# A change to a kernel

A Trainium2 kernel in raw Bass. Each change is traced through the code before it is run; then its result is given, and at the end why.

## The inputs

The reference program's inputs, by name, type and shape:

~~~text
L0_attn_hidden_states: float32 [8, 256, 256]
L0_attn_Wq: float32 [2048, 256]
L0_attn_Wk: float32 [2048, 256]
L0_attn_Wv: float32 [2048, 256]
L0_attn_Wg: float32 [2048, 256]
L0_attn_Wo: float32 [256, 2048]
L0_attn_Ws1: float32 [16, 256]
L0_attn_Ws2: float32 [1024, 16]
L0_attn_bs2: float32 [1024]
L0_attn_g_norm_weight: float32 [128]
L0_ffn_gate_W_packed: int32 [2048, 128]
L0_ffn_gate_scales: float32 [2048, 8]
L0_ffn_up_W_packed: int32 [2048, 128]
L0_ffn_up_scales: float32 [2048, 8]
L0_ffn_down_W_packed: int32 [256, 1024]
L0_ffn_down_scales: float32 [256, 64]
~~~

## The kernel

This version passes the check below. Parts that the changes do not touch are left out, as marked.

~~~python
from contextlib import ExitStack
import numpy as np
import concourse.bass as bass
from concourse import mybir
F32 = mybir.dt.float32
F32R = mybir.dt.float32r
F16 = mybir.dt.float16
I32 = mybir.dt.int32
ALU = mybir.AluOpType
ACT = mybir.ActivationFunctionType
AX_X = mybir.AxisListType.X
P = 128
B, T, D = 8, 256, 256
H, DK, DV, M = 16, 128, 128, 64
RANK = 16
MLP = 2048
HP = H // 2
BP = B // 2
TOK = 2 * T
KT = D // P
NT = TOK // P
NF = MLP // HP
EPS = 1e-5
CLAMP = 32.0
SCALE = DK ** -0.5
GELU_A, GELU_C = 0.044715, 0.7978845608028654
STEPS = HP * BP
GROUP = 32
SLOT_K = 3 * GROUP
WARM = 24
W_VG, W_QK, W_GU, W_OD = range(4)
def build(nc, x, w_qkvg, w_packed, w_scaled, w_slot, w_slot1, g_norm, rope_tab, out):
    with ExitStack() as ctx:
        def sb(name, shape, dt=F32):
            return ctx.enter_context(nc.sbuf_tensor(name, shape, dt))
        def sem(name):
            return ctx.enter_context(nc.semaphore(name))
# ... lines 38 to 57 left out
        ident = sb("ident", [P, P])
        esT = [sb(f"esT{i}", [P, TOK]) for i in range(2)]
        enzT = [sb(f"enzT{i}", [P, TOK]) for i in range(2)]
        esJ = sb("esJ", [P, NT, P])
# ... lines 62 to 66 left out
        G = [sb(f"G{i}", [P, NT * 256]) for i in range(2)]
# ... lines 68 to 95 left out
        bank = [ctx.enter_context(nc.psum_tensor(f"bank{i}", [P, 512], F32)) for i in range(8)]
        pj = bank[0:4]
        sc = bank[4:6]
        rg = bank[6:8]
        x_in = [sem(f"x_in{i}") for i in range(BP)]
# ... lines 101 to 112 left out
        ogT_hi, ff_sq, ff_tanh, inter_hi = sem("ogT_hi"), sem("ff_sq"), sem("ff_tanh"), sem("inter_hi")
        swapped, es_ready, J_ready, w_hi = sem("swapped"), sem("es_ready"), sem("J_ready"), sem("w_hi")
        xh_done, h1_done, ws1_hi = sem("xh_done"), sem("h1_done"), sem("ws1_hi")
        A_diag, W_diag, G_ready, okz_done, mx_done = (
            sem("A_diag"), sem("W_diag"), sem("G_ready"), sem("okz_done"), sem("mx_done"))
# ... lines 118 to 124 left out
        code_step = sem("code_step")
        ws2_lo, h1_lo = sem("ws2_lo"), sem("h1_lo")
        bn_done, mv_done, var_done, xn_done, xl_done = (
            sem("bn_done"), sem("mv_done"), sem("var_done"), sem("xn_done"), sem("xl_done"))
# ... lines 129 to 144 left out
        def wait(eng, s, value):
            if not isinstance(value, int) or value > 0:
                eng.wait_ge(s, value)
        def tokens(bp, tile=None):
            return slice(bp * TOK, (bp + 1) * TOK) if tile is None else slice(
                bp * TOK + tile * P, bp * TOK + (tile + 1) * P)
        def last_bank(h, part):
            return (sc, rg)[part][h]
        def each_stage(eng, stage):
            for hp in range(HP):
                for bp in range(BP):
                    stage(hp, bp, hp == bp == 0, hp == HP - 1 and bp == BP - 1)
        def three(pe, dst, stat, mov, start, stop):
            pe.matmul(dst, stat[0], mov[0], start=start, stop=False)
            pe.matmul(dst, stat[0], mov[1], start=False, stop=False)
            return pe.matmul(dst, stat[1], mov[0], start=False, stop=stop)
# ... lines 161 to 163 left out
            def load_x(bp):
                sp.dma_start(acc[:, bp * NT:(bp + 1) * NT, :],
                             x_rows[:, bp * NT:(bp + 1) * NT, :]).then_inc(x_in[bp], 16)
# ... lines 167 to 196 left out
        def _(pe):
            def project_vg(n, bp, hp, i, free):
                if i == 0:
                    wait(pe, w_lo, 4 * hp + W_VG + 1)
                if free:
                    pe.wait_ge(ff_gelu if i % 2 == 0 else inter_done, 2 * (n - 1) + i // 2 + 1)
                for k in range(KT):
                    mm = three(pe, pj[i][:, :], [a[:, k, tokens(bp, i)] for a in xhl],
                               [w[:, k, :] for w in wvg], k == 0, k == KT - 1)
                mm.then_inc(vg_full, 1)
            def project_qk(n, bp, hp, i):
# ... lines 208 to 213 left out
                mm.then_inc(qk_full, 1)
            def mlp_up(st, bp, hp, i):
                if i == 0:
                    wait(pe, w_lo, 4 * hp + W_GU + 1)
                pe.wait_ge(cos_done, 4 * st + i + 1)
                col = (i % 2 * 2 + i // 2) * P
                for k in range(KT):
                    mm = three(pe, pj[i][:, :], [w[:, k, col:col + P] for w in wgu],
                               [a[:, k, tokens(bp)] for a in xhl], k == 0, k == KT - 1)
                mm.then_inc(ffn_full, 1)
            def slot_scores(n, bp, hp):
                if bp == 0:
                    pe.wait_ge(ws2_lo, 4 * hp + 4)
                pe.matmul(sc[0][:, :] if n is not None else rg[0][:, :],
                          ws2[:, :], h1[:, bp, :], start=True, stop=True).then_inc(S_full, 1)
            def slot_transpose(dst, src):
                for i in range(NT):
                    mm = pe.transpose(dst[:, i * P:(i + 1) * P], src[:, i * P:(i + 1) * P], ident[:, :])
                mm.then_inc(E_full, 1)
            def scores(st, bp, i, hp):
                h, b = i // 2, i % 2
                if b == 0:
                    pe.wait_ge(roped, 4 * st + 2 * h + 2)
                dst = sc[b]
                t0 = b * T
                pe.matmul(dst[:, 0:T], qkT[:, 2 * h + 1, t0:t0 + P], qkT[:, 2 * h, t0:t0 + T],
                          start=True, stop=True)
                pe.matmul(dst[:, T:T + P], qkT[:, 2 * h + 1, t0 + P:t0 + T], qkT[:, 2 * h, t0 + P:t0 + T],
                          start=True, stop=True).then_inc(A_full, 1)
# ... lines 243 to 254 left out
            def slot_rows(st):
                pe.wait_ge(okz_done, st + 1)
                pe.wait_ge(state_off, st + 1)
                dst = sc[1]
                for i in range(NT):
                    mm = pe.transpose(dst[:, i * P:(i + 1) * P], okz[:, i * P:(i + 1) * P], ident[:, :])
                mm.then_inc(K_full, 1)
            def slot_weights(st, bp):
                for i in range(NT):
                    t = slice(i * P, (i + 1) * P)
                    for h in range(2):
                        g = slice(h * M, (h + 1) * M)
                        mm = pe.matmul(sc[h][:, t], esT[bp % 2][g, t], qe[g, t], start=True, stop=True)
                mm.then_inc(W_full, 1)
            def slot_states(st, bp):
                pe.wait_ge(v_ready, 4 * st + 4)
                for b in range(2):
                    for h in range(2):
                        m = slice(h * M, (h + 1) * M)
                        mm = pe.matmul(sc[1][m, b * DV:(b + 1) * DV], esJ[:, 2 * b, m],
                                       vS[bp % 2][:, 2 * b, h * DV:(h + 1) * DV], start=True, stop=True)
                mm.then_inc(state_full, 1)
# ... lines 277 to 292 left out
            def gated_transpose(done):
                for h in range(2):
                    pe.wait_ge(og_done, 2 * done - 1 + h)
                    for i in range(NT):
                        mm = pe.transpose(rg[h][:, i * P:(i + 1) * P],
                                          og[:, i * 256 + h * DV:i * 256 + (h + 1) * DV], ident[:, :])
                    mm.then_inc(ogT_full, 1)
            def outputs(done, b, hp, free_okz):
# ... lines 301 to 307 left out
                for tt in range(2):
                    cols = slice((2 * b + tt) * P, (2 * b + tt + 1) * P)
                    for s in range(4):
                        src = ogT if s < 2 else inter
                        mm = three(pe, rg[1 - b][:, tt * D:(tt + 1) * D],
                                   [src[u][s % 2][:, cols] for u in range(2)],
# ... lines 314 to 322 left out
            def last_outputs(i, units):
                cols = slice(i * P, (i + 1) * P)
                for s in units:
                    src = ogT if s < 2 else inter
                    if s < 2:
                        pe.wait_ge(last_hi, 2 * s + i // 2 + 1)
# ... lines 329 to 333 left out
            def transpose_x(bp, k, dst):
                if bp < 2:
                    pe.wait_ge(xn_done, bp + 1)
                else:
                    pe.wait_ge(xn_act, bp - 1)
                for i in range(NT):
                    mm = pe.transpose(dst[:, i * P:(i + 1) * P], xn[bp][:, i, k::KT], ident[:, :])
                mm.then_inc(xT_full, 1)
            def x_split(n):
                pe.wait_ge(xh_done, n)
                pe.wait_ge(xl_done, n)
            def slot_inner(bp, dst):
                x_split(KT * (bp + 1))
                for k in range(KT):
                    mm = three(pe, dst[:, :], [w[:, k, :] for w in ws1_s],
                               [a[:, k, tokens(bp)] for a in xhl], k == 0, k == KT - 1)
                mm.then_inc(h1_full, 1)
            pe.wait_ge(ident_set, 1)
            for i in range(WARM):
                pe.matmul(pj[3][:, 0:P], ident[:, :], ident[:, :], start=True, stop=True)
            for k in range(KT):
                transpose_x(0, k, rg[k])
            for i in range(NT):
                for k in range(KT):
                    if i == 0:
                        x_split(k + 1)
                        pe.wait_ge(w_lo if k else vg0_lo, 1)
                    mm = three(pe, pj[i][:, :], [a[:, k, tokens(0, i)] for a in xhl],
                               [w[:, k, :] for w in wvg], k == 0, k == KT - 1)
                mm.then_inc(vg_full, 1)
            pe.wait_ge(ws1_lo, 1)
            slot_inner(0, rg[0])
            project_qk(0, 0, 0, 0)
            project_qk(0, 0, 0, 1)
            transpose_x(1, 0, rg[1])
            transpose_x(1, 1, sc[0])
            project_qk(0, 0, 0, 2)
            project_qk(0, 0, 0, 3)
            pe.wait_ge(h1_done, 2)
            pe.wait_ge(h1_lo, 1)
            slot_scores(None, 0, 0)
            slot_inner(1, sc[1])
            def stage(hp, bp, first, last):
                st = 4 * hp + bp
                nbp = (bp + 1) % BP
                nhp = hp + 1 if bp == BP - 1 else hp
                php = hp - 1 if bp == 0 else hp
                prep = st + 2 if st < 2 else None
                if first:
                    mlp_up(st, bp, hp, 0)
                    mlp_up(st, bp, hp, 1)
                for i in (0, 1):
                    if first and i == 1:
                        pe.wait_ge(h1_done, 4)
                        pe.wait_ge(h1_lo, 2)
                    if not first:
                        pe.wait_ge(W_diag, 2 * st - 1 + i)
                    scores(st, bp, i, hp)
                if first:
                    mlp_up(st, bp, hp, 2)
                else:
                    mlp_up(st, bp, hp, 0)
                    mlp_up(st, bp, hp, 1)
                for i in (2, 3):
                    pe.wait_ge(A_off, 4 * st + i - 1)
                    scores(st, bp, i, hp)
                if not first:
                    mlp_up(st, bp, hp, 2)
                mlp_up(st, bp, hp, 3)
                if first:
                    pe.wait_ge(es_ready, 1)
                    slot_transpose(rg[0], esT[0])
                if not first:
                    gated_transpose(st)
                if not last:
                    pe.wait_ge(A_off, 4 * st + 3)
                    slot_scores(st, nbp, nhp)
                if not last:
                    project_vg(st + 1, nbp, nhp, 0, True)
                if not last:
                    project_vg(st + 1, nbp, nhp, 1, True)
                if not first:
                    pe.wait_ge(ogT_hi, 2 * st - 1)
                    pe.wait_ge(ogT_lo, 2 * st - 1)
                slot_reads(st)
                slot_states(st, bp)
                if not first:
                    outputs(st, 0, php, None)
                if not last:
                    project_vg(st + 1, nbp, nhp, 2, True)
                if prep:
                    pe.wait_ge(clip_done, st + 2)
                    transpose_x(prep, 0, sc[0])
                slot_rows(st)
                if prep:
                    x_split(KT * prep + 1)
                    transpose_x(prep, 1, sc[0])
                if not first:
                    outputs(st, 1, php, st + 1)
                if not last:
                    project_vg(st + 1, nbp, nhp, 3, True)
                pe.wait_ge(p_ready, st + 1)
                if not first:
                    pe.wait_ge(acc_done, 2 * st - 1)
                for i in range(NT):
                    mm = pe.transpose(rg[1][:, i * P:(i + 1) * P], sm[:, i * P:(i + 1) * P], ident[:, :])
                mm.then_inc(pT_full, 1)
                if not last:
                    project_qk(st + 1, nbp, nhp, 0)
                if prep:
                    slot_inner(prep, sc[0])
                if not last:
                    project_qk(st + 1, nbp, nhp, 1)
                if not last:
                    project_qk(st + 1, nbp, nhp, 2)
                pe.wait_ge(qe_ready, st + 1)
                if not last:
                    pe.wait_ge(es_ready, st + 2)
                    slot_transpose(rg[1], esT[nbp % 2])
                    pe.wait_ge(clip_done, st + 2)
                if prep:
                    pe.wait_ge(h1_done, 2 * prep + 2)
                    pe.wait_ge(h1_lo, prep + 1)
                slot_weights(st, bp)
                carried(st, last)
                if last:
                    pe.wait_ge(inter_done, 2 * STEPS)
                    pe.wait_ge(inter_lo, 2 * STEPS)
                    last_outputs(0, (2, 3))
                    last_outputs(1, (2, 3))
                if not last:
                    project_qk(st + 1, nbp, nhp, 3)
                values(st, bp, 0)
                values(st, bp, 1)
            each_stage(pe, stage)
# ... lines 469 to 475 left out
        def _(act):
            def split_hi(hp, which):
                if which == W_VG:
                    wait(act, vg_full, 16 * hp)
                    act.wait_ge(raw_in, 16 * hp + 16)
                    dst, src = wvg[0][:, :, :], raw_k[:, :, 512:1024]
                elif which == W_QK:
                    wait(act, qk_full, 16 * hp)
                    act.wait_ge(raw_in, 16 * hp + 16)
                    dst, src = wqk[0][:, :, :], raw_k[:, :, 0:512]
                elif which == W_GU:
                    wait(act, ffn_full, 16 * hp)
                    act.wait_ge(mlp_w, 2 * hp + 2)
                    dst, src = wgu[0][:, :, :], mlp_raw
                else:
                    wait(act, out_full, 8 * hp)
                    act.wait_ge(out_w, hp + 1)
                    act.wait_ge(down_w, 2 * hp + 2)
                    dst, src = wod[0][:, :, :].rearrange("p s c -> p (s c)"), od_raw
                act.activation(dst, src, ACT.Copy).then_inc(w_hi, 1)
            def prepare_scales(hp):
                act.wait_ge(scaled_in, 16 * hp + 16)
                act.activation(scaled[:, 0:512], scaled[:, 0:512], ACT.Copy, scale=2.0 ** 14)
                act.activation(scaled[:, 512:768], scaled[:, 512:768], ACT.Copy, scale=2.0 ** 13).then_inc(scales_set, 1)
            def prepare_out(hp):
                act.wait_ge(w_lo, 4 * hp + W_QK + 1)
                act.activation(od_raw[:, 0:512], scaled[:, 768:1280], ACT.Copy, scale=gn[:, 0:1]).then_inc(out_w, 1)
            def split_slot(hp):
                wait(act, S_full, BP * hp)
                act.wait_ge(ws2_in, 16 * hp + 16)
                act.activation(ws2[:, :], ws2_raw[:, :], ACT.Copy).then_inc(ws2_hi, 1)
            def copy_v(n, par, i):
                act.wait_ge(vg_full, 4 * n + i + 1)
                if i == 0:
                    wait(act, o_full, 2 * (n - 1))
                act.activation(vS[par][:, i, :], pj[i][:, 0:256], ACT.Copy).then_inc(v_ready, 1)
                wait(act, G_ready, 4 * n + i - 1)
                act.activation(th[i % 2][:, :], pj[i][:, 256:512], ACT.Tanh, scale=0.5).then_inc(gtanh, 1)
            def swap_halves(n, i):
                act.wait_ge(qk_full, 4 * n + i + 1)
                wait(act, roped, 4 * n + i - 1)
                act.activation(xs[i % 2][0:64, :], pj[i][64:128, :], ACT.Copy)
                act.activation(xs[i % 2][64:128, :], pj[i][0:64, :], ACT.Copy).then_inc(swapped, 1)
            def slot_exp(n, par):
                act.wait_ge(clip_done, n + 1)
                act.activation(esT[par][:, :], esT[par][:, :], ACT.Exp).then_inc(es_ready, 1)
            def copy_J(n, src):
                act.wait_ge(E_full, n + 1)
                wait(act, ok_full, n)
                act.activation(esJ[:, :, :].rearrange("p n m -> p (n m)"), src, ACT.Copy).then_inc(J_ready, 1)
            def softmax_exp(st):
                act.wait_ge(mx_done, st + 1)
                wait(act, pT_full, st)
                wait(act, rs_done, st)
                src = sc[1]
                for g in range(8):
                    c = slice(g * M, (g + 1) * M)
                    ins = act.activation(sm[:, c], src[:, c], ACT.Exp, bias=mx[:, g:g + 1], accum_out=ssum[:, g:g + 1])
                ins.then_inc(p_ready, 1)
            def off_diagonal(st, i):
                act.wait_ge(A_diag, 4 * st + i + 1)
                act.activation(At[i][:, 1, :], sc[i % 2][:, P:2 * P], ACT.Copy, scale=SCALE).then_inc(A_off, 1)
            def copy_state(st):
                act.wait_ge(state_full, st + 1)
                act.activation(state[:, :, :].rearrange("p b d -> p (b d)"), sc[1][:, 0:2 * DV],
                               ACT.Copy).then_inc(state_off, 1)
            def square_o(st, h):
# ... lines 543 to 548 left out
            def gated_hi(done, h):
                act.wait_ge(ogT_full, 2 * (done - 1) + h + 1)
                wait(act, out_full, 2 * (done - 1))
                act.activation(ogT[0][h][:, :], rg[h][:, :], ACT.Copy).then_inc(ogT_hi, 1)
            def gate_square(st, e):
                act.wait_ge(ffn_full, 4 * st + 2 * e + 1)
                wait(act, inter_done, 2 * (st - 1) + e + 1)
                act.activation(ffa[e][:, :], pj[2 * e][:, :], ACT.Square,
                               scale=GELU_A ** 0.5).then_inc(ff_sq, 1)
            def gate_tanh(st, e):
                act.wait_ge(ff_arg, 2 * st + e + 1)
                act.activation(ffb[e][:, :], ffb[e][:, :], ACT.Tanh, scale=GELU_C).then_inc(ff_tanh, 1)
            def hidden_hi(st, e):
                act.wait_ge(inter_done, 2 * st + e + 1)
                wait(act, out_full, 2 * st)
                act.activation(inter[0][e][:, :], ffb[e][:, :], ACT.Copy).then_inc(inter_hi, 1)
            def x_hi(bp, k, src):
                act.wait_ge(xT_full, KT * bp + k + 1)
                act.activation(xh[:, k, tokens(bp)], src[:, :], ACT.Copy).then_inc(xh_done, 1)
            def x_scale_act(bp):
                act.wait_ge(xnb_done, bp - 1)
                if bp == 3:
                    act.wait_ge(xT_full, KT * bp)
                for i in range(NT):
                    ins = act.activation(xn[bp][:, i, :], acc[:, bp * NT + i, :], ACT.Identity,
                                         bias=xnb[:, i:i + 1], scale=xrs[:, i:i + 1])
                ins.then_inc(xn_act, 1)
            def inner_copy(bp, src):
                act.wait_ge(h1_full, bp + 1)
                for g in range(2):
                    rows = slice(g * GROUP, g * GROUP + RANK)
                    act.activation(h1[rows, bp, :], src[rows, :], ACT.Copy).then_inc(h1_done, 1)
            act.wait_ge(raw0_in, 16)
            act.activation(wvg[0][:, 0, :], raw_k[:, 0, 512:1024], ACT.Copy).then_inc(vg0_hi, 1)
            act.activation(wvg[0][:, 1, :], raw_k[:, 1, 512:1024], ACT.Copy).then_inc(w_hi, 1)
            x_hi(0, 0, rg[0])
            x_hi(0, 1, rg[1])
            split_hi(0, W_QK)
            act.wait_ge(ws1_in, 16)
            for k in range(KT):
                ins = act.activation(ws1_s[0][:, k, :], ws1[:, k, :], ACT.Copy)
            ins.then_inc(ws1_hi, 1)
            copy_v(0, 0, 0)
            copy_v(0, 0, 1)
            prepare_scales(0)
            split_slot(0)
            copy_v(0, 0, 2)
            copy_v(0, 0, 3)
            act.wait_ge(const_set, 4)
            inner_copy(0, rg[0])
            swap_halves(0, 0)
            swap_halves(0, 1)
            split_hi(0, W_GU)
            x_hi(1, 0, rg[1])
            x_hi(1, 1, sc[0])
            swap_halves(0, 2)
            swap_halves(0, 3)
            inner_copy(1, sc[1])
            def stage(hp, bp, first, last):
                st = 4 * hp + bp
                npar = (bp + 1) % 2
                more = hp < HP - 1
                prep = st + 2 if st < 2 else None
                if first:
                    gate_square(st, 0)
                off_diagonal(st, 0)
                off_diagonal(st, 1)
                if not first:
                    gate_square(st, 0)
                gate_tanh(st, 0)
                if first:
                    slot_exp(0, 0)
                if bp == 1:
                    split_hi(hp, W_OD)
                if bp == 0 and not first:
                    prepare_out(hp)
                if bp == 2 and more:
                    prepare_scales(hp + 1)
                if bp == 3 and more:
                    split_hi(hp + 1, W_VG)
                off_diagonal(st, 2)
                if bp == 3 and more:
                    split_hi(hp + 1, W_QK)
                off_diagonal(st, 3)
                gate_square(st, 1)
                if first:
                    x_scale_act(prep)
                if not first:
                    gated_hi(st, 0)
                    gated_hi(st, 1)
                gate_tanh(st, 1)
                if first:
                    copy_J(0, rg[0][:, :])
                if not last:
                    slot_exp(st + 1, npar)
                    copy_v(st + 1, npar, 0)
                    copy_v(st + 1, npar, 1)
                copy_state(st)
                if bp == 3 and more:
                    split_hi(hp + 1, W_GU)
                if st == 1:
                    x_scale_act(prep)
                if first:
                    act.wait_ge(const_in, 32)
                    act.activation(gn[:, :], gn[:, :], ACT.Copy, scale=0.5).then_inc(gn_half, 1)
                    act.wait_ge(gn_half, 1)
                    prepare_out(0)
                if prep:
                    x_hi(prep, 0, sc[0])
                    x_hi(prep, 1, sc[0])
                if last:
                    hidden_hi(st, 0)
                    hidden_hi(st, 1)
                softmax_exp(st)
                if not last:
                    copy_v(st + 1, npar, 2)
                    copy_v(st + 1, npar, 3)
                    hidden_hi(st, 0)
                    hidden_hi(st, 1)
                if not last:
                    swap_halves(st + 1, 0)
                if prep:
                    inner_copy(prep, sc[0])
                if not last:
                    swap_halves(st + 1, 1)
                if bp == 2 and more:
                    split_slot(hp + 1)
                if not last:
                    copy_J(st + 1, rg[1][:, :])
                    swap_halves(st + 1, 2)
                    swap_halves(st + 1, 3)
                square_o(st, 0)
                square_o(st, 1)
            each_stage(act, stage)
            for h in range(2):
                for p in range(2):
                    act.wait_ge(ogT_full, 2 * (STEPS - 1) + 2 * h + p + 1)
                    act.activation(ogT[0][h][:, p * 256:(p + 1) * 256], last_bank(h, p)[:, 0:256],
                                   ACT.Copy).then_inc(last_hi, 1)
        @block.vector
        def _(dve):
            cos = rope[:, 0, :].unsqueeze(1).to_broadcast([P, 2, T])
            sin = rope[:, 1, :].unsqueeze(1).to_broadcast([P, 2, T])
            def two(ap):
                return ap.rearrange("p (b t) -> p b t", b=2)
            def score_diagonal(st, i):
                dve.wait_ge(A_full, 4 * st + i + 1)
                wait(dve, ok_full, st)
                src = sc[i % 2][:, 0:3 * P].rearrange("p (n t) -> p n t", n=3)
                dve.tensor_tensor(At[i][:, 0:3:2, :], src[:, 0:3:2, :], mask_a[:, :, :], ALU.mult).then_inc(A_diag, 1)
            def weight_diagonal(st, h):
                dve.wait_ge(W_full, st + 1)
                wait(dve, o_full, 2 * st)
                src = sc[h][:, :].rearrange("p (n t) -> p n t", n=NT)
                mask = mask_w[:, 0, :].unsqueeze(1).to_broadcast([P, NT, P])
                dve.tensor_tensor(Wt[h][:, :, :], src, mask, ALU.mult).then_inc(W_diag, 1)
            def norm_arg(done):
                dve.wait_ge(ms_done, 2 * done)
                dve.wait_ge(rs2_done, done)
                wait(dve, mse_done, done - 1)
                dve.tensor_tensor(msn[:, :], ms[:, :], rs2[:, :], ALU.mult).then_inc(msn_done, 1)
                dve.wait_ge(msn_done, done)
                wait(dve, pow_done, done - 1)
                dve.tensor_scalar(mse[:, :], msn[:, :], 1.0 / DV, EPS, ALU.mult, ALU.add).then_inc(mse_done, 1)
            def gate_scale(done):
                dve.wait_ge(pow_done, done)
                wait(dve, og_done, 2 * (done - 1))
                dve.tensor_tensor(scal[:, :], rstd[:, :], rs[:, :], ALU.mult).then_inc(scal_done, 1)
                dve.wait_ge(scal_done, done)
                wait(dve, ogT_full, 2 * (done - 1))
            def gate_o(par, h):
                for i in range(NT):
                    c = slice(i * 256 + h * DV, i * 256 + (h + 1) * DV)
                    ins = dve.scalar_tensor_tensor(
                        out=og[:, c], in0=rg[h][:, i * DV:(i + 1) * DV], scalar=scal[:, 2 * i + h:2 * i + h + 1],
                        in1=G[par][:, c], op0=ALU.mult, op1=ALU.mult)
                ins.then_inc(og_done, 1)
            def gated_lo(done, h):
                dve.wait_ge(ogT_hi, 2 * (done - 1) + h + 1)
                wait(dve, out_full, 2 * (done - 1))
                dve.tensor_tensor(ogT[1][h][:, :], rg[h][:, :], ogT[0][h][:, :].bitcast(F32),
                                  ALU.subtract).then_inc(ogT_lo, 1)
            def clip(n, par, src):
                dve.wait_ge(S_full, n + 1)
                wait(dve, W_full, n - 1)
                wait(dve, scan_done, 2 * (n - 1))
                dve.tensor_scalar(esT[par][:, :], src, CLAMP, -CLAMP, ALU.min, ALU.max).then_inc(clip_done, 1)
            def gate_g(n, par, i):
                dve.wait_ge(gtanh, 4 * n + i + 1)
                if i == 0:
                    wait(dve, og_done, 2 * (n - 1))
                dve.scalar_tensor_tensor(out=G[par][:, i * 256:(i + 1) * 256], in0=th[i % 2][:, :], scalar=1.0,
                                         in1=pj[i][:, 256:512], op0=ALU.add, op1=ALU.mult).then_inc(G_ready, 1)
            def cumulate(n, par):
                dve.wait_ge(es_ready, n + 1)
                wait(dve, qe_ready, n - 1)
                for b in range(2):
                    c = slice(b * T, (b + 1) * T)
                    dve.tensor_tensor_scan(enzT[par][:, c], esT[par][:, c], esT[par][:, c], 0.0,
                                           ALU.add, ALU.max).then_inc(scan_done, 1)
            def invert(n, par, b):
                dve.wait_ge(scan_done, 2 * n + b + 1)
                c = slice(b * T, (b + 1) * T)
                dve.reciprocal(enzT[par][:, c], enzT[par][:, c]).then_inc(enz_ready, 1)
            def softmax_in(st, par):
                dve.wait_ge(ok_full, st + 1)
                dve.wait_ge(enz_ready, 2 * st + 2)
                wait(dve, K_full, st)
                dve.tensor_tensor(okz[:, :], rg[0][:, :], enzT[par][:, :], ALU.mult).then_inc(okz_done, 1)
            def softmax_max(st):
                dve.wait_ge(K_full, st + 1)
                wait(dve, p_ready, st)
                dve.tensor_reduce(mx[:, :], sc[1][:, :].rearrange("p (g m) -> p g m", m=M),
                                  AX_X, ALU.max, negate=True).then_inc(mx_done, 1)
            def softmax_inverse(st):
# ... lines 764 to 769 left out
            def add_share(done, bp, b):
                dve.wait_ge(out_full, 2 * (done - 1) + b + 1)
                wait(dve, acc_done, 2 * (done - 1) + b)
                a = acc[:, bp * NT + 2 * b:bp * NT + 2 * b + 2, :].rearrange("p n c -> p (n c)")
                dve.tensor_tensor(a, rg[1 - b][:, :], a, ALU.add).then_inc(acc_done, 1)
            def gate_arg(st, e):
                dve.wait_ge(ff_sq, 2 * st + e + 1)
                wait(dve, inter_lo, 2 * (st - 1) + e + 1)
                dve.scalar_tensor_tensor(out=ffb[e][:, :], in0=ffa[e][:, :], scalar=1.0, in1=pj[2 * e][:, :],
                                         op0=ALU.add, op1=ALU.mult).then_inc(ff_arg, 1)
            def gate_gelu(st, e):
                dve.wait_ge(ff_tanh, 2 * st + e + 1)
                dve.scalar_tensor_tensor(out=ffa[e][:, :], in0=ffb[e][:, :], scalar=1.0, in1=pj[2 * e][:, :],
                                         op0=ALU.add, op1=ALU.mult).then_inc(ff_gelu, 1)
            def hidden(st, e):
                dve.wait_ge(ff_gelu, 2 * st + e + 1)
                dve.wait_ge(ffn_full, 4 * st + 2 * e + 2)
                dve.tensor_tensor(ffb[e][:, :], pj[2 * e + 1][:, :], ffa[e][:, :], ALU.mult).then_inc(inter_done, 1)
            def slot_query(st, par):
                dve.wait_ge(pT_full, st + 1)
                wait(dve, o_full, 2 * st)
                dve.tensor_tensor(qe[:, :], rg[1][:, :], enzT[par][:, :], ALU.mult).then_inc(qe_ready, 1)
            def rope_cos(n, i):
                dve.wait_ge(swapped, 4 * n + i + 1)
                wait(dve, roped, 4 * n + i - 1)
                dve.tensor_tensor(two(ra[i % 2][:, :]), two(pj[i][:, :]), cos, ALU.mult).then_inc(cos_done, 1)
            def rope_sin(n, i):
                dve.tensor_tensor(two(xs[i % 2][:, :]), two(xs[i % 2][:, :]), sin, ALU.mult).then_inc(sin_done, 1)
            def decode(hp, part):
                if part == 0:
                    dve.wait_ge(packed_in, 16 * hp + 16)
                    ins = dve.tensor_scalar(packed[:, :], packed[:, :], 0xFF, None, ALU.bitwise_and)
                else:
                    dve.wait_ge(code_step, 5 * hp + part)
                if part == 1:
                    ins = dve.scalar_tensor_tensor(out=codes[:, :], in0=packed[:, :], scalar=12, in1=packed[:, :],
                                                   op0=ALU.logical_shift_left, op1=ALU.bitwise_or)
                if part == 2:
                    ins = dve.tensor_scalar(packed[:, :], codes[:, :], 9, 0x0E000E00, ALU.logical_shift_left,
                                            ALU.bitwise_and)
                if part == 3:
                    ins = dve.tensor_scalar(codes[:, :], codes[:, :], 12, -0x7FFF8000, ALU.logical_shift_left,
                                            ALU.bitwise_and)
                if part == 4:
                    ins = dve.tensor_tensor(packed[:, :], packed[:, :], codes[:, :], ALU.bitwise_or)
                ins.then_inc(code_step, 1)
            def x_stats(bp):
                dve.wait_ge(x_in[bp], 16)
                wait(dve, mv_done, NT * bp)
                wait(dve, xn_done, min(bp, 2))
                wait(dve, xnb_done, bp - 2)
                for i in range(NT):
                    dve.bn_stats(bns[:, i, :], acc[:, bp * NT + i, :]).then_inc(bn_done, 1)
                for i in range(NT):
                    dve.wait_ge(bn_done, bp * NT + i + 1)
                    if i == 0 and bp:
                        dve.wait_ge(xpow_done, bp)
                    dve.bn_aggr(mv[:, i, :], bns[:, i, :]).then_inc(mv_done, 1)
                dve.wait_ge(mv_done, (bp + 1) * NT)
                dve.tensor_scalar(xvar[:, :], mv[:, :, 1], EPS, None, ALU.add).then_inc(var_done, 1)
            def x_scale(bp):
# ... lines 831 to 834 left out
                ins.then_inc(xn_done, 1)
            def x_bias(bp):
                dve.wait_ge(xpow_done, bp + 1)
                wait(dve, xn_act, bp - 2)
                dve.scalar_tensor_tensor(out=xnb[:, :], in0=mv[:, :, 0], scalar=-1.0, in1=xrs[:, :],
                                         op0=ALU.mult, op1=ALU.mult).then_inc(xnb_done, 1)
            def x_lo(bp, k, src):
                dve.wait_ge(xh_done, KT * bp + k + 1)
                dve.tensor_tensor(xl[:, k, tokens(bp)], src[:, :], xh[:, k, tokens(bp)].bitcast(F32),
                                  ALU.subtract).then_inc(xl_done, 1)
            def slot_lo(hp):
                rows = slice(GROUP, 2 * GROUP)
                dve.wait_ge(ws2_hi, hp + 1)
                dve.tensor_tensor(ws2[rows, :], ws2_raw[rows, :], ws2[rows, :].bitcast(F32),
                                   ALU.subtract).then_inc(ws2_lo, 4)
            def inner_lo(bp, src):
                dve.wait_ge(h1_done, 2 * bp + 2)
                dve.tensor_tensor(h1[2 * GROUP:2 * GROUP + RANK, bp, :], src[0:RANK, :],
                                  h1[0:RANK, bp, :].bitcast(F32), ALU.subtract).then_inc(h1_lo, 1)
            x_stats(0)
            x_scale(0)
            x_lo(0, 0, rg[0])
            x_lo(0, 1, rg[1])
            x_stats(1)
            decode(0, 0)
            decode(0, 1)
            x_scale(1)
            gate_g(0, 0, 0)
            gate_g(0, 0, 1)
            decode(0, 2)
            decode(0, 3)
            decode(0, 4)
            gate_g(0, 0, 2)
            gate_g(0, 0, 3)
            slot_lo(0)
            dve.wait_ge(const_in, 32)
            dve.wait_ge(consts, 1)
            inner_lo(0, rg[0])
            rope_cos(0, 0)
            rope_sin(0, 0)
            rope_cos(0, 1)
            rope_sin(0, 1)
            x_lo(1, 0, rg[1])
            x_lo(1, 1, sc[0])
            rope_cos(0, 2)
            rope_sin(0, 2)
            rope_cos(0, 3)
            rope_sin(0, 3)
            inner_lo(1, sc[1])
            x_stats(2)
            def stage(hp, bp, first, last):
                st = 4 * hp + bp
                par, npar, pbp = bp % 2, (bp + 1) % 2, (bp - 1) % BP
                more = hp < HP - 1
                if bp == 3 and more:
                    slot_lo(hp + 1)
                prep = st + 2 if st < 2 else None
                score_diagonal(st, 0)
                score_diagonal(st, 1)
                if first:
                    clip(0, 0, rg[0][:, :])
                    x_bias(prep)
                else:
                    norm_arg(st)
                gate_arg(st, 0)
                if first:
                    gate_gelu(st, 0)
                else:
                    gate_scale(st)
                    gate_o(npar, 0)
                score_diagonal(st, 2)
                if not first:
                    gate_o(npar, 1)
                    gate_gelu(st, 0)
                score_diagonal(st, 3)
                hidden(st, 0)
                if first:
                    cumulate(0, 0)
                gate_arg(st, 1)
                if st == 1:
                    x_stats(prep)
                if not first:
                    gated_lo(st, 0)
                if not last:
                    clip(st + 1, npar, sc[0][:, :])
                if not first:
                    gated_lo(st, 1)
                gate_gelu(st, 1)
                hidden(st, 1)
                if st == 1:
                    x_bias(prep)
                if not last:
                    gate_g(st + 1, npar, 0)
                    if first:
                        invert(0, 0, 0)
                    else:
                        cumulate(st + 1, npar)
                    gate_g(st + 1, npar, 1)
                if first:
                    invert(0, 0, 1)
                softmax_in(st, par)
                if first:
                    cumulate(1, 1)
                if prep:
                    x_lo(prep, 0, sc[0])
                if not last and not prep:
                    invert(st + 1, npar, 0)
                if bp == 2 and more:
                    decode(hp + 1, 2)
                    decode(hp + 1, 3)
                softmax_max(st)
                if prep:
                    x_lo(prep, 1, sc[0])
                    invert(st + 1, npar, 0)
                if not first:
                    add_share(st, pbp, 0)
                if bp == 1 and more:
                    decode(hp + 1, 0)
                    decode(hp + 1, 1)
                if bp == 2 and more:
                    decode(hp + 1, 4)
                if not last:
                    invert(st + 1, npar, 1)
                    gate_g(st + 1, npar, 2)
                softmax_inverse(st)
                if not first:
                    add_share(st, pbp, 1)
                if not last:
                    gate_g(st + 1, npar, 3)
                slot_query(st, par)
                if not last:
                    rope_cos(st + 1, 0)
                    rope_sin(st + 1, 0)
                if prep:
                    inner_lo(prep, sc[0])
                if not last:
                    rope_cos(st + 1, 1)
                    rope_sin(st + 1, 1)
                weight_diagonal(st, 0)
                weight_diagonal(st, 1)
                if not last:
                    rope_cos(st + 1, 2)
                    rope_sin(st + 1, 2)
                    rope_cos(st + 1, 3)
                    rope_sin(st + 1, 3)
# ... lines 980 to 1015 left out
        def _(pool):
            def split_lo(hp, which):
                pool.wait_ge(w_hi, 4 * hp + which + 1)
                if which == W_VG:
                    dst, src, hi = wvg[1][:, :, :], raw_k[:, :, 512:1024], wvg[0][:, :, :]
                elif which == W_QK:
                    dst, src, hi = wqk[1][:, :, :], raw_k[:, :, 0:512], wqk[0][:, :, :]
                elif which == W_GU:
                    dst, src, hi = wgu[1][:, :, :], mlp_raw, wgu[0][:, :, :]
                else:
                    dst, src, hi = (wod[1][:, :, :].rearrange("p s c -> p (s c)"), od_raw,
                                    wod[0][:, :, :].rearrange("p s c -> p (s c)"))
                pool.tensor_tensor(dst, src, hi.bitcast(F32), ALU.subtract).then_inc(w_lo, 1)
            def dequantise(hp, which):
                halves = packed[:, :].bitcast(F16).rearrange("p (n two) -> p n two", two=2)
                pool.wait_ge(code_step, 5 * hp + 5)
                pool.wait_ge(scales_set, hp + 1)
                if which == W_GU:
                    pool.wait_ge(w_lo, 4 * hp + W_QK + 1)
                    for k in range(KT):
                        pool.tensor_tensor(mlp_raw[:, k, :], halves[:, 0:512, k], scaled[:, 0:512],
                                           ALU.mult).then_inc(mlp_w, 1)
                else:
                    for e in range(2):
                        pool.tensor_tensor(od_raw[:, 512 + e * D:512 + (e + 1) * D], halves[:, 512:768, e],
                                           scaled[:, 512:768], ALU.mult).then_inc(down_w, 1)
            def rotate(n, i):
                pool.wait_ge(cos_done, 4 * n + i + 1)
                pool.wait_ge(sin_done, 4 * n + i + 1)
                wait(pool, A_full, 4 * n)
                pool.tensor_tensor(qkT[:, i, :], ra[i % 2][:, :], xs[i % 2][:, :], ALU.add).then_inc(roped, 1)
            def norm_pow(done):
                pool.wait_ge(mse_done, done)
                wait(pool, scal_done, done - 1)
                pool.tensor_tensor(rstd[:, :], mse[:, :], mhalf[:, :], ALU.pow).then_inc(pow_done, 1)
            def hidden_lo(st, e):
                pool.wait_ge(inter_hi, 2 * st + e + 1)
                pool.tensor_tensor(inter[1][e][:, :], ffb[e][:, :], inter[0][e][:, :].bitcast(F32),
                                   ALU.subtract).then_inc(inter_lo, 1)
            pool.memset(ident[:, :], 0.0).then_inc(const_set, 1)
            pool.memset(mhalf[:, :], -0.5)
            pool.memset(mask_a[:, :, :], SCALE).then_inc(const_set, 1)
            pool.memset(mask_w[:, :, :], 1.0)
            pool.wait_ge(const_set, 1)
            pool.affine_select(out=ident[:, :], in_=ident[:, :], compare_op=ALU.not_equal, fill=1.0, base=0,
                               pattern=[[-1, P]], channel_multiplier=1).then_inc(ident_set, 1)
            pool.memset(h1[0:2 * GROUP, :, :].bitcast(F32), 1.0).then_inc(const_set, 1)
            pool.wait_ge(const_set, 3)
            pool.memset(h1[2 * GROUP:, :, :].bitcast(F32), 0.0).then_inc(const_set, 1)
            pool.wait_ge(const_set, 4)
            for m in (mask_a, mask_w):
                ins = pool.affine_select(out=m[:, :, :], in_=m[:, :, :], compare_op=ALU.is_ge, fill=0.0, base=0,
                                         pattern=[[0, 2], [1, P]], channel_multiplier=-1)
            ins.then_inc(consts, 1)
            def x_pow(bp):
                pool.wait_ge(var_done, bp + 1)
                wait(pool, xn_done, min(bp, 2))
                wait(pool, xn_act, bp - 2)
                pool.tensor_tensor(xrs[:, :], xvar[:, :], mhalf[:, 0:NT], ALU.pow).then_inc(xpow_done, 1)
            x_pow(0)
            pool.wait_ge(xn_done, 1)
            for k in range(KT):
                pool.wait_ge(w_hi if k else vg0_hi, 1)
                pool.tensor_tensor(wvg[1][:, k, :], raw_k[:, k, 512:1024], wvg[0][:, k, :].bitcast(F32),
                                   ALU.subtract).then_inc(w_lo if k else vg0_lo, 1)
            split_lo(0, W_QK)
            x_pow(1)
            pool.wait_ge(ws1_hi, 1)
            pool.tensor_tensor(ws1_s[1][:, :, :], ws1, ws1_s[0][:, :, :].bitcast(F32), ALU.subtract).then_inc(ws1_lo, 1)
            dequantise(0, W_GU)
            rotate(0, 0)
            split_lo(0, W_GU)
            for i in range(1, 4):
                rotate(0, i)
            x_pow(2)
            def stage(hp, bp, first, last):
                st = 4 * hp + bp
                more = hp < HP - 1
                if not first:
                    norm_pow(st)
                if bp == 1:
                    dequantise(hp, W_OD)
                    split_lo(hp, W_OD)
                if st == 1:
                    x_pow(3)
                if bp == 3 and more:
                    split_lo(hp + 1, W_VG)
                    split_lo(hp + 1, W_QK)
                if bp == 3 and more:
                    dequantise(hp + 1, W_GU)
                    split_lo(hp + 1, W_GU)
                hidden_lo(st, 0)
                hidden_lo(st, 1)
                if not last:
                    for i in range(4):
                        rotate(st + 1, i)
            each_stage(pool, stage)
            for h in range(2):
                c = slice(h, 8, 2)
                pool.wait_ge(mse_done, STEPS + h)
                if h == 0:
                    pool.wait_ge(scal_done, STEPS - 1)
                pool.tensor_tensor(rstd[:, c], mse[:, c], mhalf[:, c], ALU.pow).then_inc(pow_done, 1)
def lay_out(a):
    c = np.ascontiguousarray
    def heads(w):
        return w.reshape(HP, 2, P, P, KT).transpose(0, 3, 4, 1, 2)
# ... lines 1123 to 1126 left out
    def units(w):
        return w.reshape(HP, P, 2, w.shape[1]).transpose(0, 3, 2, 1).reshape(HP, w.shape[1], 2 * P)
# ... lines 1129 to 1143 left out
def rope_table():
    pos = np.arange(T, dtype=np.float32)
    inv = (1.0 / np.power(np.float32(10000.0), np.arange(0, DK, 2, dtype=np.float32) / np.float32(DK))).astype(np.float32)
    ang = inv[:, None] * pos[None, :]
    cos, sin = np.cos(ang).astype(np.float32), np.sin(ang).astype(np.float32)
    return np.ascontiguousarray(np.stack([np.concatenate([cos, cos]), np.concatenate([-sin, sin])], axis=1))
def kernel(**inputs):
# ... lines 1151 to 1155 left out
    args = [nc.dram_tensor(f"in_{n}", a.shape, mybir.dt.from_np(a.dtype), kind="ExternalInput").ap()
            for n, a in arrays.items()]
    out = nc.dram_tensor("out_0", (B, T, D), F32, kind="ExternalOutput").ap()
# ... lines 1159 to 1162 left out
~~~

## The check

Each version is built for the chip and then run in the instruction-level simulator with its race detector on. The run must end, and the outputs must be finite and agree with the reference within bounds. A version can fail by a data race, a semaphore race, a deadlock, NaN or inf, wrong values, a read of memory that it has not written, or a refusal by the build. The simulator fills memory that was never written with NaN and refuses most reads of bytes that still belong to an earlier tile. The race detector takes semaphore waits and drains, with what follows from them, as order. Queue order serves between TensorE's matmuls and transposes, except in the row-tile case below; on another engine it does not order a compute instruction's write after an earlier compute instruction's read, whatever the distance. It also counts as data races, when nothing orders them, two engines on one PSUM bank and 32-partition quadrant, reads included; two matmuls from different row tiles of one tiling mode into one bank and quadrant; and two Pool instructions in which different Q7 cores both read or both write the same 16 partitions, the cores being counted from each operand's start partition. A wait on an engine's compute instruction covers its earlier compute instructions. Most reads of SBUF or PSUM bytes last written under another tensor's name are refused, padding included.

## Change 1, to the kernel above

~~~diff
--- before.py
+++ after.py
@@ -372,7 +372,7 @@
             pe.wait_ge(h1_done, 2)
             pe.wait_ge(h1_lo, 1)
             slot_scores(None, 0, 0)
-            slot_inner(1, sc[1])
+            slot_inner(1, rg[1])
             def stage(hp, bp, first, last):
                 st = 4 * hp + bp
                 nbp = (bp + 1) % BP
@@ -382,15 +382,17 @@
                 if first:
                     mlp_up(st, bp, hp, 0)
                     mlp_up(st, bp, hp, 1)
+                    pe.wait_ge(es_ready, 1)
+                    slot_transpose(rg[0], esT[0])
                 for i in (0, 1):
-                    if first and i == 1:
-                        pe.wait_ge(h1_done, 4)
-                        pe.wait_ge(h1_lo, 2)
                     if not first:
                         pe.wait_ge(W_diag, 2 * st - 1 + i)
                     scores(st, bp, i, hp)
                 if first:
                     mlp_up(st, bp, hp, 2)
+                    mlp_up(st, bp, hp, 3)
+                    pe.wait_ge(h1_done, 4)
+                    pe.wait_ge(h1_lo, 2)
                 else:
                     mlp_up(st, bp, hp, 0)
                     mlp_up(st, bp, hp, 1)
@@ -399,10 +401,7 @@
                     scores(st, bp, i, hp)
                 if not first:
                     mlp_up(st, bp, hp, 2)
-                mlp_up(st, bp, hp, 3)
-                if first:
-                    pe.wait_ge(es_ready, 1)
-                    slot_transpose(rg[0], esT[0])
+                    mlp_up(st, bp, hp, 3)
                 if not first:
                     gated_transpose(st)
                 if not last:
@@ -424,8 +423,10 @@
                 if prep:
                     pe.wait_ge(clip_done, st + 2)
                     transpose_x(prep, 0, sc[0])
+                if first:
+                    transpose_x(prep, 1, rg[1])
                 slot_rows(st)
-                if prep:
+                if st == 1:
                     x_split(KT * prep + 1)
                     transpose_x(prep, 1, sc[0])
                 if not first:
@@ -433,7 +434,9 @@
                 if not last:
                     project_vg(st + 1, nbp, nhp, 3, True)
                 pe.wait_ge(p_ready, st + 1)
-                if not first:
+                if first:
+                    x_split(KT * (prep + 1))
+                else:
                     pe.wait_ge(acc_done, 2 * st - 1)
                 for i in range(NT):
                     mm = pe.transpose(rg[1][:, i * P:(i + 1) * P], sm[:, i * P:(i + 1) * P], ident[:, :])
@@ -598,12 +601,13 @@
             inner_copy(0, rg[0])
             swap_halves(0, 0)
             swap_halves(0, 1)
-            split_hi(0, W_GU)
             x_hi(1, 0, rg[1])
             x_hi(1, 1, sc[0])
+            split_hi(0, W_GU)
+            slot_exp(0, 0)
             swap_halves(0, 2)
             swap_halves(0, 3)
-            inner_copy(1, sc[1])
+            inner_copy(1, rg[1])
             def stage(hp, bp, first, last):
                 st = 4 * hp + bp
                 npar = (bp + 1) % 2
@@ -611,13 +615,12 @@
                 prep = st + 2 if st < 2 else None
                 if first:
                     gate_square(st, 0)
+                    copy_J(0, rg[0][:, :])
                 off_diagonal(st, 0)
                 off_diagonal(st, 1)
                 if not first:
                     gate_square(st, 0)
                 gate_tanh(st, 0)
-                if first:
-                    slot_exp(0, 0)
                 if bp == 1:
                     split_hi(hp, W_OD)
                 if bp == 0 and not first:
@@ -631,16 +634,14 @@
                     split_hi(hp + 1, W_QK)
                 off_diagonal(st, 3)
                 gate_square(st, 1)
-                if first:
-                    x_scale_act(prep)
                 if not first:
                     gated_hi(st, 0)
                     gated_hi(st, 1)
                 gate_tanh(st, 1)
-                if first:
-                    copy_J(0, rg[0][:, :])
                 if not last:
                     slot_exp(st + 1, npar)
+                    if first:
+                        x_scale_act(prep)
                     copy_v(st + 1, npar, 0)
                     copy_v(st + 1, npar, 1)
                 copy_state(st)
@@ -655,7 +656,7 @@
                     prepare_out(0)
                 if prep:
                     x_hi(prep, 0, sc[0])
-                    x_hi(prep, 1, sc[0])
+                    x_hi(prep, 1, rg[1] if first else sc[0])
                 if last:
                     hidden_hi(st, 0)
                     hidden_hi(st, 1)
@@ -872,16 +873,17 @@
             inner_lo(0, rg[0])
             rope_cos(0, 0)
             rope_sin(0, 0)
+            x_lo(1, 0, rg[1])
+            x_lo(1, 1, sc[0])
             rope_cos(0, 1)
             rope_sin(0, 1)
-            x_lo(1, 0, rg[1])
-            x_lo(1, 1, sc[0])
+            clip(0, 0, rg[0][:, :])
             rope_cos(0, 2)
             rope_sin(0, 2)
+            cumulate(0, 0)
             rope_cos(0, 3)
             rope_sin(0, 3)
-            inner_lo(1, sc[1])
-            x_stats(2)
+            inner_lo(1, rg[1])
             def stage(hp, bp, first, last):
                 st = 4 * hp + bp
                 par, npar, pbp = bp % 2, (bp + 1) % 2, (bp - 1) % BP
@@ -892,25 +894,26 @@
                 score_diagonal(st, 0)
                 score_diagonal(st, 1)
                 if first:
-                    clip(0, 0, rg[0][:, :])
-                    x_bias(prep)
+                    gate_arg(st, 0)
+                    x_stats(2)
+                    gate_gelu(st, 0)
+                    score_diagonal(st, 2)
+                    score_diagonal(st, 3)
+                    hidden(st, 0)
+                    invert(0, 0, 0)
+                    gate_arg(st, 1)
+                    x_bias(2)
                 else:
                     norm_arg(st)
-                gate_arg(st, 0)
-                if first:
-                    gate_gelu(st, 0)
-                else:
+                    gate_arg(st, 0)
                     gate_scale(st)
                     gate_o(npar, 0)
-                score_diagonal(st, 2)
-                if not first:
+                    score_diagonal(st, 2)
                     gate_o(npar, 1)
                     gate_gelu(st, 0)
-                score_diagonal(st, 3)
-                hidden(st, 0)
-                if first:
-                    cumulate(0, 0)
-                gate_arg(st, 1)
+                    score_diagonal(st, 3)
+                    hidden(st, 0)
+                    gate_arg(st, 1)
                 if st == 1:
                     x_stats(prep)
                 if not first:
@@ -926,12 +929,10 @@
                 if not last:
                     gate_g(st + 1, npar, 0)
                     if first:
-                        invert(0, 0, 0)
+                        invert(0, 0, 1)
                     else:
                         cumulate(st + 1, npar)
                     gate_g(st + 1, npar, 1)
-                if first:
-                    invert(0, 0, 1)
                 softmax_in(st, par)
                 if first:
                     cumulate(1, 1)
@@ -944,7 +945,7 @@
                     decode(hp + 1, 3)
                 softmax_max(st)
                 if prep:
-                    x_lo(prep, 1, sc[0])
+                    x_lo(prep, 1, rg[1] if first else sc[0])
                     invert(st + 1, npar, 0)
                 if not first:
                     add_share(st, pbp, 0)
@@ -1083,9 +1084,8 @@
             pool.wait_ge(ws1_hi, 1)
             pool.tensor_tensor(ws1_s[1][:, :, :], ws1, ws1_s[0][:, :, :].bitcast(F32), ALU.subtract).then_inc(ws1_lo, 1)
             dequantise(0, W_GU)
-            rotate(0, 0)
             split_lo(0, W_GU)
-            for i in range(1, 4):
+            for i in range(4):
                 rotate(0, i)
             x_pow(2)
             def stage(hp, bp, first, last):
~~~

### Trace

1. Hunks in order.
- PE prologue: `slot_inner(1, ...)` goes from `sc[1]` to `rg[1]`.
- PE stage 0: `slot_transpose(rg[0], esT[0])` moves before the scores. The `h1_done` 4 and `h1_lo` 2 waits move after `mlp_up` 3, which itself moves before scores 2 and 3.
- PE prep: for st 0 the second x transpose goes to `rg[1]`, ahead of `slot_rows`, without `x_split(5)`. An `x_split(6)` is added before the `sm` transposes.
- ACT prologue: `x_hi(1, *)` comes before `split_hi(0, W_GU)`, `slot_exp(0, 0)` moves in, and `inner_copy(1)` reads `rg[1]`.
- ACT stage 0: `copy_J(0)` is early, `x_scale_act(2)` follows `slot_exp(1)`, and `x_hi(2, 1)` reads `rg[1]`.
- DVE prologue: `x_lo(1, *)`, `clip(0)` and `cumulate(0)` are placed among the ropes, and `x_stats(2)` leaves.
- DVE stage 0: reordered, with `x_stats(2)`, the inverts and `x_bias(2)` placed inside. `x_lo(2, 1)` reads `rg[1]`.
- Pool: `rotate(0, 0)` follows `split_lo(0, W_GU)`.

2. Is `rg[1]` free for `slot_inner(1, rg[1])`? It holds `transpose_x(1, 0, rg[1])`, read by `x_hi(1, 0)` and `x_lo(1, 0)`. `slot_inner` begins with `x_split(KT * (bp + 1))`, that is `xh_done` ≥ 4 and `xl_done` ≥ 4. Both readers fall within those counts. The same wait frees `sc[0]`, which held the other transpose, for scores 0.

3. Scores 1 write `sc[1]` with no h1 wait now. No x data is placed in `sc[1]` before that, so the removed wait guarded nothing that remains there. The new holder, `rg[1]`, is read by `inner_copy(1, rg[1])` and then `inner_lo`, which waits `h1_done` 4. PE next writes `rg[1]` in `transpose_x(prep, 1, rg[1])`, after `pe.wait_ge(h1_done, 4)` and `pe.wait_ge(h1_lo, 2)`. `slot_scores(0, 1, 0)`, which reads `h1[:, 1, :]`, also follows them.

4. Can the prologue cycle?
- ACT: swaps 0 and 1 need `roped` −1 and 0, so there is no wait. `x_hi(1, *)` needs `xT_full` 3 and 4, which PE gives after two qk projections. `split_hi(0, W_GU)` needs `mlp_w` 2.
- Pool: `dequantise(0, W_GU)` stands before `split_lo` and needs `code_step` 5, `scales_set` 1 and `w_lo` 2, all earlier.
- `split_lo(0, W_GU)` needs `w_hi` 3. The increments are vg k=1, QK, GU, so the third is that ACT instruction. Only then comes `rotate(0, 0)`.
- The first users of `roped` are swap 2 and cos 2 (`roped` ≥ 1). Swap 2 stands after `split_hi` on ACT. Nothing before the split needs `roped`.

5. Does `slot_exp(0, 0)` ahead of swap 2 block? It needs `clip_done` 1. DVE reaches `clip` after cos 1 (`swapped` 2, already issued on ACT) and `x_lo` (`xh_done` 4, also before `slot_exp`). `clip` needs `S_full` 1, from PE after qk 2 and 3, `h1_done` 2 and `h1_lo` 1. The waits of `project_qk` are left out; its printed callers show no new order on PE. DVE then does cos 2 (`swapped` 3), which ACT gives after `slot_exp`, and `cumulate(0)` needs `es_ready` 1, also earlier on ACT. There is no cycle.

6. Early `slot_transpose(rg[0], esT[0])`: `rg[0]` held the slot scores read by `clip(0)`. The chain `clip_done` 1, `slot_exp`, `es_ready` 1 and the PE wait closes both that read and the write of `esT[0]`. `cumulate` reads the same `esT[0]` concurrently, but both only read.
`copy_J(0)` waits `E_full` 1. PE gets there after `mlp_up` 0 and 1, which need `w_lo` 3 and `cos_done` 1 and 2. ACT's preceding `gate_square(0, 0)` needs only `ffn_full` 1.

7. Does early `copy_J` remove an order that `slot_reads` used? Formerly `J_ready` 1 came after `off_diagonal(0, 3)`; now it does not. In stage 0 `slot_states` writes `sc[1]`, last read by that instruction, with a printed wait only on `v_ready` 4. DVE's half is covered: `project_vg(1, ..., 1)` waits `inner_done` 1, and `hidden(0, 0)` follows `score_diagonal(0, 3)`. ACT's half depends on `slot_reads`, whose lines are left out. For st > 0 the wait `ogT_hi` ≥ 2·st − 1 covers it, because `gated_hi(st, 0)` follows `off_diagonal(st, 3)`. This remains the open place and cannot be charged as a fault.

8. Stage 0 order on DVE. `gate_arg(0, 0)` needs `ff_sq` 1. `x_stats(2)` needs `x_in[2]`, `mv_done` 8, `xn_done` 2 and `xpow_done` 2, all from earlier work. `gate_gelu(0, 0)` needs `ff_tanh` 1; ACT gives it after off-diagonals 0 and 1, whose `A_diag` 1 and 2 precede on DVE. Score diagonal 2 needs `A_full` 3, and PE's waits there are `cos_done` 4, the h1 pair, `A_off` 1 and `roped` 4, all available.
Pool stands at `x_pow(2)` waiting `var_done` 3, but all four rotations precede it, so scores are not held. `x_bias(2)` then gets `xpow_done` 3. The stats buffers have their waits inside `x_stats`, so moving it leaves no reuse uncovered.

9. ACT `x_scale_act(2)` after `slot_exp(1)`: the latter needs `clip_done` 2, and DVE's `clip(1)` comes after `x_bias(2)`. Neither needs ACT's later work. `gate_tanh(0, 1)` needs `ff_arg` 2, given before `x_bias`. PE's `transpose_x(2, *)` needs `xn_act` 1, and DVE and ACT reach that without PE's transposes. The storage of `xn` is left out.

10. `rg[1]` in stage 0 after the transpose: `x_hi(2, 1, rg[1])` waits `xT_full` 6, the sixth transpose increment. `x_lo` waits `xh_done` 6. The next PE write is the `sm` transpose, behind `x_split(KT * (prep + 1))`, that is 6 of each. DVE reaches `x_lo(2, 1)` after `softmax_max(0)`, which needs `K_full` 1, and PE gives that in `slot_rows` before this wait. `slot_inner(2, sc[0])` is also covered. The Trainium skill's page on PSUM warns that two engines on one bank and quadrant collide, reads included; here ACT then DVE are chained by `xh_done`.

11. Stage 1: prep = 3, `x_split(7)`, and both transposes and readers use `sc[0]` since `first` is false. `x_scale_act(3)` waits `xT_full` 6, and `x_pow(3)` waits `xn_act` 1. For a middle stage, st 13, PE's `mlp_up` 2 and 3 after scores and DVE's else branch give the old order. The last stage likewise.

12. Inverts: `invert(0, 0, 0)` needs `scan_done` 1, `invert(0, 0, 1)` needs 2, and `softmax_in` needs `enz_ready` 2 after both. `clip(2)` rewrites `esT[0]` behind `W_full` 1 and `scan_done` 2. `mlp_up` 3 writes `pj[3]` after `cos_done` 4, and cos 3 itself follows swap 3.

13. Weighing: no printed line shows a cycle, an uncovered bank or a wrong count. The riskiest new access is `transpose_x(prep, 1, rg[1])`, closed by the moved `h1_lo` 2 wait before it and by `x_split(6)` after it. The remaining doubt is the unseen wait set of `slot_reads` in stage 0, which would be a race if it leaned on `J_ready` alone. The forecast is a pass.

Verdict before the run: it passes the check (chance of passing: 80 in 100).

### Result

The version passed the check. It also gave the right result on a Trainium2 chip.

## Why change 1 passed

A near version deadlocked:

~~~text
DeadlockException: Deadlock detected!
simulate(): machine quiescent with 32 timeline(s) still parked — deadlock:
  core 0 I-10787: parked on SemWait { wait: SyncWait { sync_type: semaphore, id: 138, ant_name: Some("ff_tanh"), wait_mode: sem_ge_imm, wait_value: Some(2), wait_reg: None }, receive_overhead_ns: 7 }
  core 0 I-14699: parked on SemWait { wait: SyncWait { sync_type: semaphore, id: 139, ant_name: Some("inter_hi"), wait_mode: sem_ge_imm, wait_value: Some(1), wait_reg: None }, receive_overhead_ns: 35 }
[cut]
~~~

From that version to this one:

~~~diff
--- before.py
+++ after.py
@@ -635,6 +635,4 @@
                 off_diagonal(st, 3)
                 gate_square(st, 1)
-                if first:
-                    x_scale_act(prep)
                 if not first:
                     gated_hi(st, 0)
@@ -643,4 +641,6 @@
                 if not last:
                     slot_exp(st + 1, npar)
+                    if first:
+                        x_scale_act(prep)
                     copy_v(st + 1, npar, 0)
                     copy_v(st + 1, npar, 1)
@@ -903,4 +903,5 @@
                     invert(0, 0, 0)
                     gate_arg(st, 1)
+                    x_bias(2)
                 else:
                     norm_arg(st)
@@ -924,5 +925,5 @@
                 gate_gelu(st, 1)
                 hidden(st, 1)
-                if prep:
+                if st == 1:
                     x_bias(prep)
                 if not last:
~~~

The tightest place is the ACT and DVE order in stage 0. `x_scale_act(2)` opens with `act.wait_ge(xnb_done, bp - 1)`, which is `xnb_done` 1, and only `x_bias(2)` supplies it.

In the near version ACT met this wait before `gate_tanh(0, 1)`. DVE held `x_bias(2)` behind `gate_gelu(0, 1)`, which needs `ff_tanh` 2 from that same `gate_tanh`. That is a cycle. The message fits: one wait is on `ff_tanh` 2, the count of `gate_gelu(0, 1)`. The other, `inter_hi` 1, is likely Pool's `hidden_lo(0, 0)`, starved because `hidden_hi` stands later on the stopped ACT queue. The `xnb_done` wait is not in the printed part, so its place in the cycle comes from the code.

The passing version puts `x_bias(2)` after `gate_arg(st, 1)`, needing only `xpow_done` 3, and puts `x_scale_act(prep)` after `gate_tanh(st, 1)` and `slot_exp(st + 1, npar)`. By the code either move alone opens this cycle (not run). The rule is from the code: an engine's stream stops at an unmet wait, so the increment must not need anything later on that stream.

The moved PSUM data is also closed: `x_split(KT * (prep + 1))`, or 6 of each, precedes the rewrite of `rg[1]`.

The trace in hindsight. The forecast was right. Step 9 decided it: it sets `x_bias(2)` before `clip(1)` and finds `ff_arg` 2 given before `x_bias`, though it does not write out the `xnb_done` 1 wait. Step 7 has one false name: "waits `inner_done` 1"; the semaphore is `inter_done`, and the count 1 is right.

Step 7's open doubt, ACT's read of `sc[1]` in `off_diagonal(0, 3)` before `slot_states`, is settled for the check by the clean race detector; the order that covers it is not printed, likely in `slot_reads`. Steps 5, 7 and 9 touched left-out lines (`project_qk`, `slot_reads`, the storage of `xn`) and said so.

To carry over. When instructions move between two engines' streams, take each wait ahead of a moved instruction and check that its increment does not stand, on the other engine, behind a wait that only a later instruction of the first can meet; here `xnb_done` against `ff_tanh`.
